# A change to a kernel

A Trainium2 kernel in raw Bass. Each change is traced through the code before it is run; then its result is given, and at the end why.

## The inputs

The reference program's inputs, by name, type and shape:

~~~text
x: float32 [4, 512, 256]
ctx_1024: float32 [4, 512, 256]
g_xattn: float32 [2]
g_ffn: float32 [2]
L0_ffn_gate_w: float32 [32, 256]
L0_ffn_expert_gate: float32 [32, 128, 256]
L0_ffn_expert_up: float32 [32, 128, 256]
L0_ffn_expert_down: float32 [32, 256, 128]
L0_ffn_shared_gate_w: float32 [128, 256]
L0_ffn_shared_up_w: float32 [128, 256]
L0_ffn_shared_down_w: float32 [256, 128]
L1_xattn_w_sim: float32 [768]
L1_xattn_b_sim: float32 [1]
L1_xattn_W_qv: float32 [1024, 256]
L1_xattn_b_qv: float32 [256]
L1_ffn_gate_w: float32 [8, 256]
L1_ffn_gate_bias: float32 [8]
L1_ffn_w1: float32 [8, 256, 256]
L1_ffn_w3: float32 [8, 256, 256]
L1_ffn_w2: float32 [8, 256, 256]
L1_ffn_sw1: float32 [512, 256]
L1_ffn_sw3: float32 [512, 256]
L1_ffn_sw2: float32 [256, 512]
~~~

## The kernel

This version passes the check below. Parts that the changes do not touch are left out, as marked.

~~~python
from contextlib import ExitStack
import concourse.bass as bass
from concourse import mybir
P = 128
BATCH, SEQ, DIM = 4, 512, 256
TOKENS = BATCH * SEQ
TILES = TOKENS // P
TPB = SEQ // P
CH = DIM // P
HEADS, HD = 16, 16
PAIRS = HEADS // 2
BAND = 64
WIN = P + 2 * BAND
# ... lines 14 to 20 left out
EPS = 1e-5
FF = 128
UNITS = TILES * PAIRS
WCOLS = 2 * CH * FF + DIM
E0, TOP0, GROUPS0, TOPG0 = 32, 8, 8, 4
E1, TOP1 = 8, 2
SH0, SH1 = 1, 4
SLOTS = P
BLOCKS = ((TOKENS * TOP0 - E0) // SLOTS + E0, (TOKENS * TOP1 - E1) // SLOTS + E1)
# ... lines 30 to 32 left out
XG_RING, Y_RING, W_RING = 8, 3, 4
FIRST, PFIRST = (0, BLOCKS[0]), (0, PAIRED[0])
ALU = mybir.AluOpType
ACT = mybir.ActivationFunctionType
AX_X = mybir.AxisListType.X
# ... lines 38 to 41 left out
U32 = mybir.dt.uint32
I32 = mybir.dt.int32
RMAX = bass.bass_isa.ReduceOp.max
RADD = bass.bass_isa.ReduceOp.add
# ... lines 46 to 49 left out
def gated_xattn_moe_kernel(nc, x_in, kt_in, v_in, ctx_in, ctxt_in, consts_in, gates_in, rw0_in, w0_in,
                           wsim_in, w1row_in, bsim_in, wqv_in, bqv_in, rw1_in, rbias1_in, w1_in, out):
    ctx = ExitStack()
    with ctx:
        def sb(name, shape, dt, scope=ctx):
            return scope.enter_context(nc.sbuf_tensor(name, shape, dt))
        def sem(name):
            return ctx.enter_context(nc.semaphore(name))
        bank = [ctx.enter_context(nc.psum_tensor(f"bank{i}", [P, 512], F32)) for i in range(8)]
        x = sb("x", [P, TILES, DIM], F32)
        consts = sb("consts", [P, P + 2 + TPB * WIN], F32)
        ident = consts[:, 0:P]
# ... lines 62 to 64 left out
        tg = sb("tg", [P, 4], F32)
        stats = sb("stats", [P, TILES, 6], F32)
        meanvar = sb("meanvar", [P, TILES, 2], F32)
# ... lines 68 to 73 stand in the diff
        kst = sb("kst", [P, PAIRS, KCOLS], F32R, a0)
        kraw = sb("kraw", [P, 2, 896], F32, a0)
        khl0 = sb("khl0", [P, 2, 2, P + WIN], F32R, a0)
# ... lines 77 to 93 left out
        xn = sb("xn", [P, TILES, DIM], F32)
# ... lines 95 to 102 left out
        before = sb("before", [P, P], BF16)
        ones = sb("ones", [P, P], BF16)
        slot_of = sb("slot_of", [P, TILES, 8], U32)
# ... lines 106 to 165 left out
        a1 = ExitStack()
        yg0 = sb("yg0", [P, Y_TILES, TOP0, DIM], F32, a1)
        craw = sb("craw", [P, 2, CH, SEQ], F32, a1)
        traw = sb("traw", [P, 2, TPB, DIM], F32, a1)
        enc = sb("enc", [P, CH, SEQ], F32, a1)
        aenc = sb("aenc", [P, CH, SEQ], F32, a1)
        prob1 = sb("prob1", [P, TPB, SEQ], F32, a1)
        p1t = sb("p1t", [P, TPB, SEQ], F32, a1)
        hq = sb("hq", [P, CH, SEQ], F32, a1)
        prod = sb("prod", [P, CH, SEQ], F32, a1)
        wqv = sb("wqv", [P, 4 * CH, DIM], F32, a1)
        w14 = sb("w14", [P, CH, DIM], F32, a1)
# ... lines 178 to 184 stand in the diff
        nm1 = sb("nm1", [P, TPB], F32, a1)
        den1 = sb("den1", [P, TPB], F32, a1)
# ... lines 187 to 199 stand in the diff
        s_bandf = sem("band_loaded")
        s_gates = sem("gates_loaded")
        s_x = [sem(f"x_loaded{b}") for b in range(BATCH)]
        s_kraw = sem("kraw_loaded")
        s_vraw = [sem(f"vraw_loaded{i}") for i in range(2)]
        s_tg = sem("tanh_ready")
# ... lines 206 to 212 stand in the diff
        s_kst0 = s_yst = [sem(f"stored{g}_") for g in range(4)]
        s_kst = {i: sem(f"k_stacked{i}") for i in (1, 2)}
        s_va = sem("v_parts_act")
# ... lines 216 to 232 left out
        LEFT = {
# ... lines 234 to 236 left out
            "xn": 4,
# ... lines 238 to 269 left out
        class Moe:
            def __init__(self, n):
                self.n = {k: n * v for k, v in LEFT.items()}
                self.rs = sem(f"route_step{n}")
                self.wload = [sem(f"w_loaded_{i}_{n}") for i in range(2)]
# ... lines 275 to 277 left out
                self.xn = own["xn"]
# ... lines 279 to 305 left out
                self.brow = own["brow"]
                self.exp = own["exp"]
                self.rows = own["rows"]
# ... lines 309 to 315 stand in the diff
        s_xtl = sem("slots_copied")
        s_sye = sem("s_y_scaled")
        s_sw = sem("expert_loaded")
        s_xg = [sem(f"gathered_{i}_") for i in range(XG_RING)]
        s_yg = [sem(f"y_gathered_{i}_") for i in range(Y_TILES)]
# ... lines 321 to 339 left out
        def q_transpose(pe, t, h, par, to):
            pe.wait_ge(s_ql, t + 1)
            for j in range(4):
                src = f32(qn[:, par, 4 * h + j].rearrange("p a b -> p (a b)"))
                mm = pe.transpose(to[:, j * P:(j + 1) * P], src, ident)
            mm.then_inc(s_tq, 1)
        def attention_tensor(pe):
# ... lines 347 to 349 left out
            def step(t, k, par, last):
                u = 8 * t + k
                if not last:
# ... lines 353 to 366 left out
                    for hh in range(2):
                        ks = kst[:, k, 128 * t:128 * t + WIN] if isinstance(t, int) else kst[:, k, bass.ds(128 * t, WIN)]
                        mm = pe.matmul(sp[:, hh * WIN:(hh + 1) * WIN], qm[:, par, hh, k, :], ks,
                                       start=False, stop=True, skip_group_check=True)
                    mm.then_inc(s_s, 1)
# ... lines 372 to 374 left out
                if late(u, 3) and not (isinstance(u, int) and u - 3 >= UNITS):
# ... lines 376 to 378 left out
                    for hh in range(2):
                        for kb in range(2):
                            mm = pe.transpose(bank[2 + (k + 1) % 2][:, hh * WIN + kb * P:hh * WIN + kb * P + P],
                                              prob[:, (k + 1) % 4, hh, kb * P:(kb + 1) * P], ident)
                    mm.then_inc(s_pt, 1)
                if late(u, 5):
# ... lines 385 to 393 left out
                    for hh in range(2):
# ... lines 395 to 397 left out
                        for kb in range(2):
# ... lines 399 to 402 left out
                            for part in (pth, ptl):
                                mm = pe.matmul(o, part[:, (k + 3) % 4, hh, kb * P:(kb + 1) * P], vv,
                                               start=(n == 0), stop=(n == 3))
                                n += 1
                    mm.then_inc(s_pv, 1)
# ... lines 408 to 574 left out
        def attention_pool(pool):
# ... lines 576 to 581 left out
            def q_mask(t, par, h):
# ... lines 583 to 586 left out
                for hh in range(2):
                    m = head_mask[:, hh:hh + 1].unsqueeze(2).broadcast_to([P, 4, P])
                    nc.gpsimd.tensor_tensor(qm[:, par, hh, pairs], f32(qst[:, pairs, :]), m, ALU.mult).then_inc(s_qm, 1)
            def x_update(t, h):
                n = 2 * t + h
                pool.wait_ge(s_o, 2 * n + 2)
                nc.gpsimd.tensor_tensor(rdeng[:, h, :], rden[:, h, :], tg[:, 0:1].broadcast_to([P, PAIRS]),
                                        ALU.mult).then_inc(s_rr, 1)
                pool.wait_ge(s_rr, n + 1)
                nc.gpsimd.tensor_tensor(osum[:, h], osum[:, h],
                                        rdeng[:, h, :].unsqueeze(2).broadcast_to([P, PAIRS, HD]),
                                        ALU.mult).then_inc(s_os, 1)
# ... lines 599 to 603 left out
                nc.gpsimd.tensor_tensor(xt, xt, osum[:, h].rearrange("p a b -> p (a b)"), ALU.add).then_inc(s_xa, 1)
# ... lines 605 to 622 left out
            nc.gpsimd.tensor_copy(identb[:, :], ident).then_inc(s_identb, 1)
# ... lines 624 to 628 left out
            for b in range(1, BATCH):
# ... lines 630 to 640 left out
            ln_rsqrt(pool, 1, 0)
            ln_rsqrt(pool, 1, 1)
            x_update(TILES - 1, 1)
            ln_rsqrt(pool, 1, 2)
        def ln_stats(dve, n, b):
# ... lines 646 to 649 left out
            op.then_inc(s_ln[n], 1)
            dve.wait_ge(s_ln[n], 2 * b + 1)
            for t in range(TPB * b, TPB * b + TPB):
                op = nc.vector.bn_aggr(meanvar[:, t, :], stats[:, t, :])
            op.then_inc(s_ln[n], 1)
        def ln_rsqrt(pool, n, b):
            ts = slice(TPB * b, TPB * b + TPB)
            pool.wait_ge(s_ln[n], 2 * b + 2)
# ... lines 658 to 665 stand in the diff
            op.then_inc(ready, 1)
        X_BANKS = ((0, 2), (1, 3), (6, 7), (6, 7))
        def x_transposes(pe, m, b):
            pe.wait_ge(m.xn, m.n["xn"] + b + 1)
            if b == 3:
                pe.wait_ge(m.xl, m.n["xl"] + 2 * b)
            for c in range(CH):
                for j in range(TPB):
                    mm = pe.transpose(bank[X_BANKS[b][c]][:, j * P:(j + 1) * P],
                                      xn[:, TPB * b + j, c * P:(c + 1) * P], ident)
                mm.then_inc(m.tr, 1)
# ... lines 677 to 681 left out
        def x_low(dve, m, b):
            for c in range(CH):
                dve.wait_ge(m.xh, m.n["xh"] + 2 * b + c + 1)
                cols = slice(b * SEQ, (b + 1) * SEQ)
                nc.vector.tensor_tensor(xl[:, c, cols], bank[X_BANKS[b][c]][:, :], f32(xh[:, c, cols]),
                                        ALU.subtract).then_inc(m.xl, 1)
        def moe_tensor(pe, L, m, nb):
# ... lines 689 to 691 left out
            def logits(b):
# ... lines 693 to 698 left out
                for c in range(CH):
                    for wp in range(2):
                        for xp in (xh, xl):
                            mm = pe.matmul(bank[4][0:ne, :], rwhl[:, c, wp * ne:(wp + 1) * ne],
                                           xp[:, c, b * SEQ:(b + 1) * SEQ], start=(n == 0), stop=(n == 7))
                            n += 1
                mm.then_inc(m.lt, 1)
            def logits_by_token(b):
                pe.wait_ge(m.ltc, m.n["ltc"] + b + 1)
                for j in range(TPB):
                    t = TPB * b + j
                    mm = pe.transpose(bank[5][:, t * ne:(t + 1) * ne], lgt[0:ne, b % 2, j * P:(j + 1) * P],
                                      ident[0:ne, 0:ne])
                mm.then_inc(m.lg, 1)
            def gate_up(v, b, par):
# ... lines 714 to 718 left out
                for half, ready in ((0, m.gate), (1, m.up)):
# ... lines 720 to 723 left out
                    for c in range(CH):
                        w = slice((CH * half + c) * FF, (CH * half + c + 1) * FF)
                        for wp, xp in ((wh, xh), (wh, xl), (wl, xh)):
                            mm = pe.matmul(o[:, :], wp[:, par, w], xp[:, c, b * SEQ:(b + 1) * SEQ],
                                           start=(n == 0), stop=(n == 5))
                            n += 1
                    mm.then_inc(ready, 1)
            def down(v, b, par):
                vp = b % 2
                if v == 1:
                    pe.wait_ge(m.xl, m.n["xl"] + 2 * BATCH)
# ... lines 735 to 737 left out
                for j in range(TPB):
                    o = bank[6 + j // 2][:, (j % 2) * DIM:(j % 2 + 1) * DIM]
                    n = 0
                    for hp, wp in ((hidh, wh), (hidh, wl), (hidl, wh)):
                        mm = pe.matmul(o, hp[:, vp, j * P:(j + 1) * P], wp[:, par, 2 * CH * FF:WCOLS],
                                       start=(n == 0), stop=(n == 2))
                        n += 1
                mm.then_inc(m.y, 1)
            def ranks():
# ... lines 747 to 755 left out
                for t in range(TILES):
                    mm = pe.matmul(bank[5][:, 0:ne], ones[:, :], mask[:, t, 0:ne], start=(t == 0),
                                   stop=(t == TILES - 1))
                mm.then_inc(m.rank, 1)
            def table(tiles):
                for t in tiles:
                    pe.wait_ge(m.hots, m.n["hots"] + t + 1)
                    for j in range(top):
                        mm = pe.matmul(bank[5][:, P:P + cols], hot_tok[:, t % 2, :, j], hot_hi[:, t % 2, 0:cols, j],
# ... lines 765 to 814 left out
        def sparse_tensor(pe, L, m):
            first, blocks, halves = FIRST[L], BLOCKS[L], 1 + L
            slot = {}
            def slots_transposed(i):
# ... lines 819 to 821 left out
                for c in range(CH):
                    mm = pe.transpose(bank[i % 2][:, c * P:(c + 1) * P], xg[:, (first + i) % XG_RING, c * P:(c + 1) * P],
                                      ident)
                mm.then_inc(s_xt, 1)
            def gate_up(k):
# ... lines 827 to 830 left out
                for c in range(CH):
                    w = sw[:, bass.ds(slot[i] + u, 1), 0:2 * CH * FF].rearrange("p a (h c f) -> p (a h) c f", h=2, c=CH)
                    mm = pe.matmul(bank[2 + k % 2][:, 0:2 * FF], xgt[:, i % 3, c * P:(c + 1) * P], w[:, :, c, :],
# ... lines 834 to 869 left out
        def moe_scalar(act, L, m, nb, route):
# ... lines 871 to 927 left out
            for v in range(4, 4 * nb):
# ... lines 929 to 931 left out
                if v % 4 == 2 and v // 4 + 1 < nb:
                    weights_hi(v // 4 + 1, (v // 4 + 1) % 2, 16 * ((v // 4 + 1) // 2 + 1))
        def sparse_scalar(act, L, m):
            first, blocks, halves = FIRST[L], BLOCKS[L], 1 + L
            def silu(k):
                act.wait_ge(s_sgate, UNITS + first + k + 1)
                if k >= 2:
                    act.wait_ge(s_sh, UNITS + first + k - 1)
                nc.scalar.activation(ssil[:, k % 2, :], bank[2 + k % 2][:, 0:FF], ACT.Silu).then_inc(s_ssil, 1)
            def y_scaled(i, e):
                q = PFIRST[L] + i // 2
                act.wait_ge(s_sy, UNITS + first + halves * (i + 1))
                if i % 2 == 0 and q >= Y_RING:
                    act.wait_ge(s_yst[q % Y_RING], 64 + 16 * (q // Y_RING))
                nc.scalar.activation(ysb[:, q % Y_RING, i % 2, :], bank[6 + i % 2][:, 0:DIM], ACT.Copy,
                                     scale=xg[:, (first + i) % XG_RING, bass.ds(DIM + e, 1)]).then_inc(s_sye, 1)
            def store(q):
                n = min(2, blocks - 2 * q)
                act.wait_ge(s_sye, first + 2 * q + n)
# ... lines 951 to 954 left out
            for k in range(blocks * halves + 2):
# ... lines 956 to 961 left out
                if scaled:
                    if i % 2 == 0 and i:
                        store(i // 2 - 1)
# ... lines 965 to 971 stand in the diff
            def add(v):
                b = v % 4
                dve.wait_ge(m.y, m.n["y"] + v + 1)
                if v >= 4:
                    dve.wait_ge(m.acc, m.n["acc"] + v - 3)
                for j in range(TPB):
                    t = TPB * b + j
                    op = nc.vector.scalar_tensor_tensor(
                        out=x[:, t, :], in0=bank[6 + j // 2][:, (j % 2) * DIM:(j % 2 + 1) * DIM],
                        scalar=tg[:, 2 + L:3 + L], in1=x[:, t, :], op0=ALU.mult, op1=ALU.add)
                op.then_inc(m.acc, 1)
            def hidden(v):
# ... lines 984 to 988 left out
                nc.vector.tensor_tensor(hid[:, vp], sil[:, vp], bank[2 + vp][:, :], ALU.mult).then_inc(m.h, 1)
# ... lines 990 to 993 left out
            if L == 0:
                ln_norm(dve, n, 0, m.xn)
                ln_norm(dve, n, 1, m.xn)
# ... lines 997 to 999 left out
                                    ALU.subtract).then_inc(m.rlo, 1)
            if L == 0:
                ln_norm(dve, n, 2, m.xn)
# ... lines 1003 to 1008 stand in the diff
            hidden(1)
            x_low(dve, m, 3)
            hidden(2)
            first()
            if L == 0:
                for part in routing:
                    part()
                hidden(3)
                add(0)
                ranked()
                weights()
                add(1)
                hots(range(0, 4))
                add(2)
                hots(range(4, 8))
                add(3)
                hots(range(8, TILES))
                indices()
            else:
                add(0)
                add(1)
                parts = {4: routing[0:1], 5: routing[1:2], 6: routing[2:3], 8: (ranked,), 9: (weights,)}
                for v in range(3, 4 * nb):
# ... lines 1032 to 1036 left out
                    add(v - 1)
# ... lines 1038 to 1044 left out
        def sparse_vector(dve, L, m):
            first, blocks, halves = FIRST[L], BLOCKS[L], 1 + L
            def slots_copied(i):
                if L == 0:
                    dve.wait_ge(s_sw, dve.value_load(needed[0:1, i:i + 1], min_val=16, max_val=16 * E0))
                dve.wait_ge(s_xt, 2 * TILES + first + i + 1)
                if i >= 3:
                    dve.wait_ge(s_sgate, UNITS + first + halves * (i - 2))
                nc.vector.tensor_copy(xgt[:, i % 3, :], bank[i % 2][:, 0:CH * P]).then_inc(s_xtl, 1)
            def hidden(k):
                dve.wait_ge(s_ssil, UNITS + first + k + 1)
                if k >= 2:
                    dve.wait_ge(s_ht, UNITS + first + k - 1)
                nc.vector.tensor_tensor(shid[:, k % 2, :], ssil[:, k % 2, :], bank[2 + k % 2][:, FF:2 * FF],
                                        ALU.mult).then_inc(s_sh, 1)
            def hidden_copied(k):
                dve.wait_ge(s_ht, UNITS + first + k + 1)
                if k >= 2:
                    dve.wait_ge(s_sy, UNITS + first + k - 1)
# ... lines 1064 to 1075 left out
        def moe_pool(pool, L, m, nb):
# ... lines 1077 to 1079 left out
            def tables():
# ... lines 1081 to 1090 left out
                               allow_small_or_imprecise_dtypes=True).then_inc(s_tabs, 1)
                nc.gpsimd.memset(ones[:, :], 1.0)
                pool.wait_ge(s_tabs, 1)
# ... lines 1094 to 1100 stand in the diff
                low(1, 1)
            for v in range(min(8, 4 * nb)):
                if v == 7:
# ... lines 1104 to 1106 left out
            if nb > 3:
                low(3, 1)
        def sparse_pool(pool, L, m):
            pool.wait_ge(m.rows, m.n["rows"] + 16 * (BATCH + 1))
            pool.wait_ge(m.idx, m.n["idx"] + 1)
            first = FIRST[L]
            for i in range(BLOCKS[L]):
                if i >= XG_RING:
                    pool.wait_ge(s_sye, first + i - XG_RING + 1)
                nc.gpsimd.indirect_dma_start(
                    xg[:, (first + i) % XG_RING, 0:ROW[L]], None, rows[L],
                    bass.IndirectOffsetOnAxis(gather_idx[:, i:i + 1], 0)).then_inc(s_xg[(first + i) % XG_RING], 16)
        def y_slots_stored(pool, L, m):
            for r in range(Y_RING):
                pool.wait_ge(s_yst[r], 64 + 16 * len(range(r, PFIRST[L] + PAIRED[L], Y_RING)))
            pool.wait_ge(m.acc, m.n["acc"] + 4 * (SH0, SH1)[L])
        def y_gathered(pool, L, t, first=0, last=TOP0):
            yg = (yg0, yg1)[L]
            if t >= Y_TILES and first == 0:
                pool.wait_ge(s_ysum, TILES * L + t - Y_TILES + 1)
            for j in range(first, min(last, (TOP0, TOP1)[L])):
                nc.gpsimd.indirect_dma_start(
                    yg[:, t % Y_TILES, j, :], None, ybuf[L],
                    bass.IndirectOffsetOnAxis(slot_of[:, t, j:j + 1], 0)).then_inc(s_yg[t % Y_TILES], 16)
        def y_pair_added(dve, L, t):
            top, yg = (TOP0, TOP1)[L], (yg0, yg1)[L]
            n = top
            while n > 2:
                n //= 2
                for tt in (t, t + 1):
# ... lines 1137 to 1141 left out
                    nc.vector.tensor_tensor(yg[:, q, 0:n, :], yg[:, q, 0:n, :], yg[:, q, n:2 * n, :],
                                            ALU.add).then_inc(s_ytree, 1)
            for tt in (t, t + 1):
# ... lines 1145 to 1151 left out
                nc.vector.tensor_tensor(ysum[:, tt % 2, :], yg[:, q, 0, :], yg[:, q, 1, :], ALU.add).then_inc(s_ysum, 1)
            for tt in (t, t + 1):
                dve.wait_ge(s_ysum, TILES * L + tt + 1)
                nc.vector.tensor_tensor(x[:, tt, :], x[:, tt, :], ysum[:, tt % 2, :], ALU.add).then_inc(s_yadd, 1)
# ... lines 1156 to 1158 left out
        def moe_sync(sp, L, m, nb, w_in):
# ... lines 1160 to 1167 left out
            for b in range(BATCH):
                ts = slice(TPB * b, TPB * b + TPB)
                sp.wait_ge(m.xn, m.n["xn"] + b + 1)
                sp.dma_start(by_token[:, ts, 0:DIM], xn[:, ts, :]).then_inc(m.rows, 16)
# ... lines 1172 to 1178 left out
        def expert_load(sp, L, w_in, v):
            if v:
                sp.wait_ge(s_sw, 16 * (E0 * L + v))
            sp.dma_start(sw[:, v % W_RING], w_in[(SH0, SH1)[L] + v]).then_inc(s_sw, 16)
# ... lines 1183 to 1189 left out
        class Chain:
            def __init__(self, eng, s):
                self.eng, self.s, self.n = eng, s, 0
            def __call__(self, op):
                op.then_inc(self.s, 1)
                self.n += 1
                self.eng.wait_ge(self.s, self.n)
# ... lines 1197 to 1271 left out
        def route0_vector(dve, m):
            link = Chain(dve, m.rs)
            sg = sc[:, :, :].rearrange("p t (g k) -> p t g k", g=GROUPS0)
            def first():
                take_logits(dve, m, E0)
            def groups():
                dve.wait_ge(m.ra, m.n["ra"] + 1)
                link(nc.vector.tensor_reduce(gs[:, :, :], sg, AX_X, ALU.add))
            def candidates():
                link(nc.vector.tensor_tensor(msc[:, :, :].rearrange("p t (g k) -> p t g k", g=GROUPS0), sg,
                                             cmp[:, :, :].unsqueeze(3).broadcast_to([P, TILES, GROUPS0, E0 // GROUPS0]),
                                             ALU.mult))
                for t in range(TILES):
                    op = nc.vector.max(top8[:, t, :], msc[:, t, :])
                link(op)
            def chosen():
                for t in range(TILES):
                    op = nc.vector.match_replace(out=rep[:, t, :], in_to_replace=top8[:, t, :], in_values=msc[:, t, :],
                                                 imm_value=-1.0)
                link(op)
                link(nc.vector.tensor_tensor(selw[:, :, :], rep[:, :, :], msc[:, :, :], ALU.not_equal))
                nc.vector.tensor_copy(mask[:, :, :], selw[:, :, :]).then_inc(m.mask, 1)
            def ranked():
                ranks_to_slots(dve, m, link, 0, selw[:, :, :])
            def weights():
                link(nc.vector.tensor_tensor(selw[:, :, :], selw[:, :, :], msc[:, :, :], ALU.mult))
                link(nc.vector.tensor_reduce(rsum[:, :], selw[:, :, :], AX_X, ALU.add))
                link(nc.vector.tensor_scalar(rsum[:, :], rsum[:, :], 1e-12, None, ALU.max))
                link(nc.vector.reciprocal(rrec[:, :], rsum[:, :]))
                link(nc.vector.tensor_scalar(rrec[:, :], rrec[:, :], tg[:, 2:3], None, ALU.mult))
                nc.vector.tensor_tensor(cw[:, :, :], selw[:, :, :], over_experts(rrec[:, :], E0), ALU.mult).then_inc(m.cw, 1)
            def hots(tiles):
                one_hots(dve, m, 0, tiles)
            def indices():
                gather_lists(dve, m, link, 0)
            return first, (groups, *mark_largest(link, TOPG0), candidates, chosen), (ranked, weights, hots, indices)
# ... lines 1308 to 1310 left out
        def route1_vector(dve, m):
            link = Chain(dve, m.rs)
            def first():
                take_logits(dve, m, E1)
                link(nc.vector.tensor_reduce(rmx[:, :], lg[:, :, 0:E1], AX_X, ALU.max))
                link(nc.vector.tensor_tensor(msc[:, :, 0:E1], lg[:, :, 0:E1], over_experts(rmx[:, :], E1), ALU.subtract))
            def softmax():
                dve.wait_ge(m.ra, m.n["ra"] + 1)
                link(nc.vector.tensor_reduce(rsum[:, :], rep[:, :, 0:E1], AX_X, ALU.add))
                link(nc.vector.reciprocal(rrec[:, :], rsum[:, :]))
                link(nc.vector.tensor_tensor(sc[:, :, 0:E1], rep[:, :, 0:E1], over_experts(rrec[:, :], E1), ALU.mult))
                link(nc.vector.tensor_tensor(gs[:, :, :], sc[:, :, 0:E1],
                                             rbias[:, :].unsqueeze(1).broadcast_to([P, TILES, E1]), ALU.add))
            sort, mark = mark_largest(link, TOP1)
            def marked():
                mark()
                nc.vector.tensor_copy(mask[:, :, 0:E1], cmp[:, :, :]).then_inc(m.mask, 1)
            def ranked():
                ranks_to_slots(dve, m, link, 1, cmp[:, :, :])
            def weights():
                link(nc.vector.tensor_tensor(selw[:, :, 0:E1], cmp[:, :, :], sc[:, :, 0:E1], ALU.mult))
                nc.vector.tensor_scalar(cw[:, :, 0:E1], selw[:, :, 0:E1], tg[:, 3:4], None, ALU.mult).then_inc(m.cw, 1)
            def hots(tiles):
                one_hots(dve, m, 1, tiles)
            def indices():
                gather_lists(dve, m, link, 1)
            return first, (softmax, sort, marked), (ranked, weights, hots, indices)
# ... lines 1338 to 1340 left out
        def sync_a1(sp):
            sp.wait_ge(s_sye, BLOCKS[0])
            for b in range(BATCH):
# ... lines 1344 to 1346 left out
                if b >= 2:
                    sp.wait_ge(A["hq"], 2 * (b - 1))
                sp.dma_start(traw[:, b % 2], ctx_in[:, b * TPB:(b + 1) * TPB, :]).then_inc(A[f"ctx{b % 2}"], 16)
                if b == 0:
                    sp.dma_start(rraw[:, :, 0:E1], rw1_in).then_inc(moe[1].rload, 16)
                    sp.dma_start(rbias[:, :], rbias1_in.broadcast_to([P, E1])).then_inc(moe[1].rload, 16)
        def parameters_a1(sp):
# ... lines 1354 to 1356 left out
            sp.dma_start(bqv1[:, :], bqv_in).then_inc(A["par"], 16)
            sp.dma_start(wqv[:, :, :], wqv_in).then_inc(A["wq"], 16)
        def tensor_a1(pe):
            def transposes(b):
                pe.wait_ge(A["xn"], b + 1)
                for c in range(CH):
                    for j in range(TPB):
                        mm = pe.transpose(bank[2 + c][:, j * P:(j + 1) * P], xn[:, TPB * b + j, c * P:(c + 1) * P],
                                          ident)
                    mm.then_inc(A["tr"], 1)
            def scores(b):
                pe.wait_ge(A[f"ctx_t{b % 2}"], 16 * (b // 2 + 1))
                pe.wait_ge(A["a"], 2 * b + 2)
                for j in range(TPB):
                    if 4 * b + j >= 2:
                        pe.wait_ge(A["p"], 4 * b + j - 1)
                    for c in range(CH):
                        mm = pe.matmul(bank[j % 2][:, :], aenc[:, c, j * P:(j + 1) * P], craw[:, b % 2, c, :],
                                       start=(c == 0), stop=(c == CH - 1))
                    mm.then_inc(A["sim"], 1)
            def probs_transposed(b):
# ... lines 1378 to 1380 left out
                for jc in range(TPB):
                    if jc >= 2:
                        pe.wait_ge(A["pth"], 4 * b + jc - 1)
                    for j in range(TPB):
# ... lines 1385 to 1393 stand in the diff
                        mm = pe.matmul(bank[6 + c][:, :], traw[:, b % 2, jc, c * P:(c + 1) * P], p1t[:, jc, :],
# ... lines 1395 to 1405 stand in the diff
                for j0 in (0, 2):
                    for g, f in ((1, hq), (2, prod), (0, enc)):
                        if j0 == 0:
                            if g == 0:
                                pe.wait_ge(A["w14"], b + 1)
                            else:
                                pe.wait_ge(A["hqh" if g == 1 else "prod"], 2 * b + 2)
# ... lines 1413 to 1419 stand in the diff
                            if g == 0:
                                mm.then_inc(A["o"], 1)
            pe.wait_ge(A["par"], 64)
            pe.wait_ge(A["wq"], 16)
            pe.wait_ge(A["one"], 1)
            for b in range(BATCH):
# ... lines 1426 to 1431 stand in the diff
                    pe.wait_ge(A["hbc"], BATCH)
                    x_transposes(pe, moe[1], 0)
                    x_transposes(pe, moe[1], 1)
                output(b)
        def scalar_a1(act):
            def encoder(b):
                for c in range(CH):
                    act.wait_ge(A["tr"], 2 * b + c + 1)
                    nc.scalar.activation(enc[:, c, :], bank[2 + c][:, :], ACT.Copy).then_inc(A["enc"], 1)
# ... lines 1441 to 1445 left out
            def row_exp(b):
                act.wait_ge(A["ngmx"], b + 1)
                nc.scalar.activation(eb[:, :], msim[:, :], ACT.Exp, bias=ngmx1[:, :],
                                     accum_out=ebs[:, :]).then_inc(A["eb"], 1)
# ... lines 1450 to 1453 left out
            def attended_copied(b):
                for c in range(CH):
                    act.wait_ge(A["hq"], 2 * b + c + 1)
                    nc.scalar.activation(hq[:, c, :], bank[6 + c][:, :], ACT.Copy).then_inc(A["hqh"], 1)
            for b in range(BATCH):
                encoder(b)
                softmax(b)
                probs_copied(b)
                row_exp(b)
                attended_copied(b)
# ... lines 1464 to 1470 stand in the diff
                for j in range(TPB):
                    if 4 * b + j:
                        dve.wait_ge(A["r"], 4 * b + j)
                    nc.vector.tensor_tensor_reduce(out=junk[:, :], in0=xn[:, TPB * b + j, :], in1=w1row[:, :], scale=1.0,
                                                   scalar=bsim[:, 0:1], op0=ALU.mult, op1=ALU.add,
                                                   accum_out=rterm[:, j:j + 1]).then_inc(A["r"], 1)
            def encoder(b):
                for c in range(CH):
                    dve.wait_ge(A["enc"], 2 * b + c + 1)
                    nc.vector.tensor_scalar(aenc[:, c, :], bank[2 + c][:, :], wsim[:, 1, c:c + 1], wsim[:, 0, c:c + 1],
                                            ALU.mult, ALU.add).then_inc(A["a"], 1)
            def maximum(b, j):
                dve.wait_ge(A["sim"], 4 * b + j + 1)
                nc.vector.tensor_reduce(nm1[:, j:j + 1], bank[j % 2][:, :], AX_X, ALU.max,
                                        negate=True).then_inc(A["nm"], 1)
            def normalised(b, j):
                dve.wait_ge(A["p"], 4 * b + j + 1)
                nc.vector.reciprocal(rd1[:, j:j + 1], den1[:, j:j + 1]).then_inc(A["rd"], 1)
                dve.wait_ge(A["rd"], 4 * b + j + 1)
                nc.vector.tensor_scalar(prob1[:, j, :], prob1[:, j, :], rd1[:, j:j + 1], None,
                                        ALU.mult).then_inc(A["pn"], 1)
            def row_maxima(b):
                dve.wait_ge(A["nm"], 4 * b + 4)
                dve.wait_ge(A["r"], 4 * b + 4)
                if b:
                    dve.wait_ge(A["eb"], b)
# ... lines 1497 to 1510 stand in the diff
                    nc.vector.tensor_tensor(prod[:, c, :], enc[:, c, :], bank[6 + c][:, :],
# ... lines 1512 to 1518 stand in the diff
                                                        in1=wqv[:, c, :], op0=ALU.mult, op1=ALU.add)
                op.then_inc(A["w14"], 1)
            def residual(b):
                for j in (0, 2, 1, 3):
# ... lines 1523 to 1525 left out
                    nc.vector.scalar_tensor_tensor(out=x[:, t, :], in0=bank[4 + j % 2][:, (j // 2) * DIM:(j // 2 + 1) * DIM], scalar=tg[:, 1:2],
                                                   in1=x[:, t, :], op0=ALU.mult, op1=ALU.add).then_inc(A["x"], 1)
            y_pair_added(dve, 0, 0)
# ... lines 1529 to 1536 stand in the diff
                    residual(b - 1)
                dve.wait_ge(A["xn"], b + 1)
                row_terms(b)
# ... lines 1540 to 1544 left out
                maximum(b, 3)
                row_maxima(b)
                normalised(b, 2)
                normalised(b, 3)
# ... lines 1549 to 1554 stand in the diff
                products(b)
                row_softmax(b)
                weights_by_bar(b)
                if b:
                    ln_norm(dve, 3, b - 1, moe[1].xn)
# ... lines 1560 to 1597 stand in the diff
                if s >= 1:
                    sp.wait_ge(s_klo, s)
                a, b = KPIECES[s]
                sp.dma_start(kraw[:, :, 0:b - a], kt_in[:, :, a:b]).then_inc(s_kraw, 16)
# ... lines 1602 to 1633 left out
            for L, (nb, w_in) in enumerate(((SH0, w0_in), (SH1, w1_in))):
# ... lines 1635 to 1641 left out
                moe_sync(sp, L, m, nb, w_in)
# ... lines 1643 to 1647 left out
            for b in range(BATCH):
                sp.wait_ge(s_yadd, TILES + TPB * (b + 1))
                sp.dma_start(out[:, b * TPB:(b + 1) * TPB, :], x[:, b * TPB:(b + 1) * TPB, :]).then_inc(s_out, 16)
            sp.wait_ge(s_out, 16 * BATCH)
        @block.tensor
        def _(pe):
            attention_tensor(pe)
            moe_tensor(pe, 0, moe[0], SH0)
            sparse_tensor(pe, 0, moe[0])
            tensor_a1(pe)
            moe_tensor(pe, 1, moe[1], SH1)
            sparse_tensor(pe, 1, moe[1])
        @block.scalar
        def _(act):
            attention_scalar(act)
            moe_scalar(act, 0, moe[0], SH0, route0_scalar)
            sparse_scalar(act, 0, moe[0])
            for r in range(Y_RING):
                act.wait_ge(s_yst[r], 64 + 16 * len(range(r, PFIRST[0] + PAIRED[0], Y_RING)))
            scalar_a1(act)
            moe_scalar(act, 1, moe[1], SH1, route1_scalar)
            sparse_scalar(act, 1, moe[1])
# ... lines 1670 to 1681 stand in the diff
        @block.gpsimd
        def _(pool):
            attention_pool(pool)
            moe_pool(pool, 0, moe[0], SH0)
            sparse_pool(pool, 0, moe[0])
            y_slots_stored(pool, 0, moe[0])
            pool_a1(pool)
            moe_pool(pool, 1, moe[1], SH1)
            sparse_pool(pool, 1, moe[1])
            y_slots_stored(pool, 1, moe[1])
            for t in range(TILES):
                y_gathered(pool, 1, t)
# ... lines 1694 to 1738 left out
~~~

## The check

Each version is built for the chip and then run in the instruction-level simulator with its race detector on. The run must end, and the outputs must be finite and agree with the reference within bounds. A version can fail by a data race, a semaphore race, a deadlock, NaN or inf, wrong values, a read of memory that it has not written, or a refusal by the build. The simulator fills memory that was never written with NaN and refuses most reads of bytes that still belong to an earlier tile.

## Change 1, to the kernel above

~~~diff
--- before.py
+++ after.py
@@ -68,6 +68,9 @@
         varp = sb("varp", [P, TILES], F32)
         minus_half = sb("minus_half", [P, TPB], F32)
         rstd = sb("rstd", [P, TILES], F32)
+        root_half = sb("root_half", [P, TPB], F32)
+        root_step = sb("root_step", [P, TPB], F32)
+        root_bits = sb("root_bits", [P, TPB], U32)
         rows = [nc.dram_tensor(f"token_rows{L}", (TOKENS, ROW[L]), F32).ap() for L in range(2)]
         ybuf = [nc.dram_tensor(f"slot_rows{L}", (BLOCKS[L] * SLOTS, DIM), F32).ap() for L in range(2)]
         a0 = ExitStack()
@@ -178,7 +181,7 @@
         wsim = sb("wsim", [P, 2, CH], F32, a1)
         w1row = sb("w1row", [P, DIM], F32, a1)
         bqv1 = sb("bqv1", [1, DIM], F32, a1)
-        ones1 = sb("ones1", [1, P], F32, a1)
+        ones1 = sb("ones1", [P, P], F32, a1)
         bsim = sb("bsim", [P, 1], F32, a1)
         junk = sb("junk", [P, DIM], F32, a1)
         rterm = sb("rterm", [P, TPB], F32, a1)
@@ -187,13 +190,11 @@
         rd1 = sb("rd1", [P, TPB], F32, a1)
         msim = sb("msim", [P, TPB], F32, a1)
         mx1 = sb("mx1", [P, 1], F32, a1)
-        gmx1 = sb("gmx1", [P, 1], F32, a1)
+        nmx1 = sb("nmx1", [1, 1], F32, a1)
         ngmx1 = sb("ngmx1", [P, 1], F32, a1)
         eb = sb("eb", [P, TPB], F32, a1)
         ebs = sb("ebs", [P, 1], F32, a1)
-        ebt = sb("ebt", [P, 1], F32, a1)
         ebr = sb("ebr", [P, 1], F32, a1)
-        batt = sb("batt", [P, TPB], F32, a1)
         hbar = sb("hbar", [P, CH], F32, a1)
         a1.close()
         s_const = sem("const_loaded")
@@ -206,7 +207,8 @@
         s_band = sem("band_ready")
         s_identb = sem("identb_ready")
         s_ln = [sem(f"ln_stats{i}") for i in range(4)]
-        s_lnp = [sem(f"ln_rsqrt{i}") for i in range(4)]
+        s_lnp = [sem(f"ln_rsqrt{i}") for i in range(2)]
+        s_root = sem("ln_root_step")
         s_fill = sem("pool_filled")
         s_khi = sem("k_hi")
         s_klo = sem("k_lo")
@@ -309,7 +311,7 @@
         moe = [Moe(0), Moe(1)]
         A = {n: sem("a1_" + n) for n in (
             "par", "wq", "ctx_t0", "ctx_t1", "ctx0", "ctx1", "xn", "tr", "enc", "a", "r", "sim", "nm", "p", "rd", "pn", "pt", "pth",
-            "msim", "mx", "gmx", "ngmx", "eb", "ebt", "ebr", "batt", "hb", "hbc", "w14", "hq", "hqh", "prod", "o", "x",
+            "msim", "mx", "mxt", "nmx", "gmx", "ngmx", "eb", "ebr", "hb", "hbc", "w14", "hq", "hqh", "prod", "o", "x",
             "one")}
         s_out = sem("out_stored")
         s_tabs = sem("tables_filled")
@@ -658,8 +660,20 @@
             nc.gpsimd.tensor_scalar(varp[:, ts], meanvar[:, ts, 1], EPS, None, ALU.add).then_inc(s_lnp[n], 1)
             pool.wait_ge(s_lnp[n], 2 * b + 1)
             nc.gpsimd.tensor_tensor(rstd[:, ts], varp[:, ts], minus_half[:, :], ALU.pow).then_inc(s_lnp[n], 1)
+        def ln_root(link, b):
+            ts = slice(TPB * b, TPB * b + TPB)
+            r = rstd[:, ts]
+            link(nc.vector.tensor_scalar(varp[:, ts], meanvar[:, ts, 1], EPS, None, ALU.add))
+            nc.vector.tensor_scalar(root_half[:, :], varp[:, ts], -0.5, None, ALU.mult)
+            link(nc.vector.tensor_scalar(root_bits[:, :], varp[:, ts].bitcast(U32), 1, None, ALU.logical_shift_right))
+            link(nc.vector.tensor_scalar(r.bitcast(U32), root_bits[:, :], -1.0, float(0x5F3759DF), ALU.mult, ALU.add))
+            for _ in range(3):
+                link(nc.vector.tensor_tensor(root_step[:, :], root_half[:, :], r, ALU.mult))
+                link(nc.vector.tensor_tensor(root_step[:, :], root_step[:, :], r, ALU.mult))
+                link(nc.vector.scalar_tensor_tensor(out=r, in0=root_step[:, :], scalar=1.5, in1=r, op0=ALU.add, op1=ALU.mult))
         def ln_norm(dve, n, b, ready):
-            dve.wait_ge(s_lnp[n], 2 * b + 2)
+            if n < 2:
+                dve.wait_ge(s_lnp[n], 2 * b + 2)
             for t in range(TPB * b, TPB * b + TPB):
                 op = nc.vector.tensor_scalar(xn[:, t, :], x[:, t, :], meanvar[:, t, 0:1], rstd[:, t:t + 1],
                                              ALU.subtract, ALU.mult)
@@ -965,7 +979,7 @@
                     y_scaled(i, e)
             for q in range((blocks - 1) // 2, PAIRED[L]):
                 store(q)
-        def moe_vector(dve, L, m, nb, first, routing, tables):
+        def moe_vector(dve, L, m, nb, root, first, routing, tables):
             n = 1 + 2 * L
             ne = (E0, E1)[L]
             ranked, weights, hots, indices = tables
@@ -1003,6 +1017,9 @@
                 x_low(dve, m, 1)
                 dve.wait_ge(s_xa, 2 * TILES)
             ln_stats(dve, n, 3)
+            if L == 1:
+                dve.wait_ge(s_ln[n], 2 * BATCH)
+                ln_root(root, 3)
             x_low(dve, m, 2)
             ln_norm(dve, n, 3, m.xn)
             hidden(0)
@@ -1094,7 +1111,8 @@
                 nc.gpsimd.tensor_scalar(before[:, :], iota_lo[:, :, 0], part_id[:, 0:1], None,
                                         ALU.is_gt).then_inc(s_tabs, 1)
             low(0, 0)
-            ln_rsqrt(pool, 1 + 2 * L, 3)
+            if L == 0:
+                ln_rsqrt(pool, 1, 3)
             if L == 0:
                 tables()
             if nb > 1:
@@ -1385,9 +1403,18 @@
                         mm = pe.transpose(bank[4 + jc % 2][:, j * P:(j + 1) * P], prob1[:, j, jc * P:(jc + 1) * P],
                                           ident)
                     mm.then_inc(A["pt"], 1)
+            def maxima_transposed(b):
+                pe.wait_ge(A["mx"], b + 1)
+                pe.transpose(bank[2][0:1, P:2 * P], mx1[:, 0:1], ident).then_inc(A["mxt"], 1)
+            def maximum_spread(b):
+                pe.wait_ge(A["nmx"], b + 1)
+                pe.matmul(bank[2][:, CH + 1:CH + 2], ones1[0:1, :], nmx1[0:1, 0:1], start=True,
+                          stop=True).then_inc(A["gmx"], 1)
             def attended(b):
                 pe.wait_ge(A[f"ctx{b % 2}"], 16 * (b // 2 + 1))
                 for c in range(CH):
+                    if c:
+                        maximum_spread(b)
                     for jc in range(TPB):
                         if c == 0:
                             pe.wait_ge(A["pth"], 4 * b + jc + 1)
@@ -1395,11 +1422,11 @@
                                        start=(jc == 0), stop=(jc == TPB - 1))
                     mm.then_inc(A["hq"], 1)
             def context_bar(b):
-                pe.wait_ge(A["batt"], b + 1)
-                pe.wait_ge(A["enc"], 2 * b + 2)
+                pe.wait_ge(A["eb"], b + 1)
+                pe.matmul(bank[2][:, CH:CH + 1], ones1[:, :], ebs[:, 0:1], start=True, stop=True)
                 for c in range(CH):
                     for j in range(TPB):
-                        mm = pe.matmul(bank[2][:, c:c + 1], xn[:, TPB * b + j, c * P:(c + 1) * P], batt[:, j:j + 1],
+                        mm = pe.matmul(bank[2][:, c:c + 1], xn[:, TPB * b + j, c * P:(c + 1) * P], eb[:, j:j + 1],
                                        start=(j == 0), stop=(j == TPB - 1))
                 mm.then_inc(A["hb"], 1)
             def output(b):
@@ -1413,7 +1440,7 @@
                         for j in (j0, j0 + 1):
                             o = bank[4 + j % 2][:, (j // 2) * DIM:(j // 2 + 1) * DIM]
                             if g == 1:
-                                pe.matmul(o, ones1[:, :], bqv1[:, :], start=True, stop=False)
+                                pe.matmul(o, ones1[0:1, :], bqv1[:, :], start=True, stop=False)
                             for c in range(CH):
                                 w = w14[:, c, :] if g == 0 else wqv[:, CH * g + c, :]
                                 mm = pe.matmul(o, f[:, c, j * P:(j + 1) * P], w, start=False, stop=(g == 0 and c == CH - 1))
@@ -1426,6 +1453,7 @@
                 transposes(b)
                 scores(b)
                 probs_transposed(b)
+                maxima_transposed(b)
                 attended(b)
                 context_bar(b)
                 if b == BATCH - 1:
@@ -1464,7 +1492,7 @@
                 if b == BATCH - 1:
                     x_high(act, moe[1], 0)
                     x_high(act, moe[1], 1)
-        def vector_a1(dve):
+        def vector_a1(dve, root):
             def row_terms(b):
                 if b:
                     dve.wait_ge(A["msim"], b)
@@ -1497,14 +1525,15 @@
                 nc.vector.tensor_tensor(msim[:, :], rterm[:, :], nm1[:, :], ALU.subtract).then_inc(A["msim"], 1)
                 dve.wait_ge(A["msim"], b + 1)
                 nc.vector.tensor_reduce(mx1[:, :], msim[:, :], AX_X, ALU.max).then_inc(A["mx"], 1)
+            def largest(b):
+                dve.wait_ge(A["mxt"], b + 1)
+                nc.vector.tensor_reduce(nmx1[:, :], bank[2][0:1, P:2 * P], AX_X, ALU.max, negate=True).then_inc(A["nmx"], 1)
             def negated_maximum(b):
                 dve.wait_ge(A["gmx"], b + 1)
-                nc.vector.tensor_scalar(ngmx1[:, :], gmx1[:, :], -1.0, None, ALU.mult).then_inc(A["ngmx"], 1)
+                nc.vector.tensor_copy(ngmx1[:, :], bank[2][:, CH + 1:CH + 2]).then_inc(A["ngmx"], 1)
             def row_softmax(b):
-                dve.wait_ge(A["ebt"], b + 1)
-                nc.vector.reciprocal(ebr[:, :], ebt[:, :]).then_inc(A["ebr"], 1)
-                dve.wait_ge(A["ebr"], b + 1)
-                nc.vector.tensor_scalar(batt[:, :], eb[:, :], ebr[:, 0:1], None, ALU.mult).then_inc(A["batt"], 1)
+                dve.wait_ge(A["hb"], b + 1)
+                nc.vector.reciprocal(ebr[:, :], bank[2][:, CH:CH + 1]).then_inc(A["ebr"], 1)
             def products(b):
                 for c in range(CH):
                     dve.wait_ge(A["hqh"], 2 * b + c + 1)
@@ -1512,7 +1541,8 @@
                                             ALU.mult).then_inc(A["prod"], 1)
             def weights_by_bar(b):
                 dve.wait_ge(A["hb"], b + 1)
-                nc.vector.tensor_copy(hbar[:, :], bank[2][:, 0:CH]).then_inc(A["hbc"], 1)
+                dve.wait_ge(A["ebr"], b + 1)
+                nc.vector.tensor_scalar(hbar[:, :], bank[2][:, 0:CH], ebr[:, 0:1], None, ALU.mult).then_inc(A["hbc"], 1)
                 dve.wait_ge(A["hbc"], b + 1)
                 for c in range(CH):
                     op = nc.vector.scalar_tensor_tensor(out=w14[:, c, :], in0=wqv[:, 3 * CH + c, :], scalar=hbar[:, c:c + 1],
@@ -1529,8 +1559,10 @@
             y_pair_added(dve, 0, 2)
             stats_of_summed(dve, 0)
             nc.vector.memset(ones1[:, :], 1.0).then_inc(A["one"], 1)
+            dve.wait_ge(s_ln[2], 2)
+            ln_root(root, 0)
+            ln_norm(dve, 2, 0, A["xn"])
             dve.wait_ge(A["par"], 64)
-            ln_norm(dve, 2, 0, A["xn"])
             for b in range(BATCH):
                 encoder(b)
                 if b:
@@ -1549,6 +1581,10 @@
                 if b:
                     dve.wait_ge(A["x"], 4 * b)
                     ln_stats(dve, 3, b - 1)
+                largest(b)
+                if b:
+                    dve.wait_ge(s_ln[3], 2 * b)
+                    ln_root(root, b - 1)
                 negated_maximum(b)
                 if b + 1 < BATCH:
                     y_pair_added(dve, 0, 4 * b + 4)
@@ -1560,38 +1596,16 @@
                 if b + 1 < BATCH:
                     y_pair_added(dve, 0, 4 * b + 6)
                     stats_of_summed(dve, b + 1)
+                    dve.wait_ge(s_ln[2], 2 * b + 4)
+                    ln_root(root, b + 1)
                     ln_norm(dve, 2, b + 1, A["xn"])
                 else:
                     x_low(dve, moe[1], 0)
                     x_low(dve, moe[1], 1)
             residual(BATCH - 1)
         def pool_a1(pool):
-            def row_max(b):
-                pool.wait_ge(A["mx"], b + 1)
-                nc.gpsimd.partition_all_reduce(gmx1[:, :], mx1[:, :], P, RMAX).then_inc(A["gmx"], 1)
-            def row_sum(b):
-                pool.wait_ge(A["eb"], b + 1)
-                nc.gpsimd.partition_all_reduce(ebt[:, :], ebs[:, :], P, RADD).then_inc(A["ebt"], 1)
-            for t in range(TPB):
+            for t in range(TILES):
                 y_gathered(pool, 0, t)
-            y_gathered(pool, 0, TPB, 0, 6)
-            for b in range(BATCH):
-                t = TPB * (b + 1)
-                ln_rsqrt(pool, 2, b)
-                if b + 1 < BATCH:
-                    y_gathered(pool, 0, t, 6, 8)
-                    y_gathered(pool, 0, t + 1)
-                row_max(b)
-                if b + 1 < BATCH:
-                    y_gathered(pool, 0, t + 2, 0, 6)
-                if b:
-                    ln_rsqrt(pool, 3, b - 1)
-                row_sum(b)
-                if b + 1 < BATCH:
-                    y_gathered(pool, 0, t + 2, 6, 8)
-                    y_gathered(pool, 0, t + 3)
-                if b + 2 < BATCH:
-                    y_gathered(pool, 0, t + 4, 0, 6)
         @block.sync
         def _(sp):
             def load_keys(s):
@@ -1670,12 +1684,13 @@
         @block.vector
         def _(dve):
             attention_vector(dve)
-            moe_vector(dve, 0, moe[0], SH0, *route0_vector(dve, moe[0]))
+            root = Chain(dve, s_root)
+            moe_vector(dve, 0, moe[0], SH0, root, *route0_vector(dve, moe[0]))
             sparse_vector(dve, 0, moe[0])
             dve.wait_ge(moe[0].rows, moe[0].n["rows"] + 16 * (BATCH + 1))
-            vector_a1(dve)
+            vector_a1(dve, root)
             dve.wait_ge(A["x"], TILES)
-            moe_vector(dve, 1, moe[1], SH1, *route1_vector(dve, moe[1]))
+            moe_vector(dve, 1, moe[1], SH1, root, *route1_vector(dve, moe[1]))
             sparse_vector(dve, 1, moe[1])
             for t in range(0, TILES, 2):
                 y_pair_added(dve, 1, t)
~~~

### Trace

1. Diff hunks in order.
- New `root_half`, `root_step` (F32) and `root_bits` (U32), 16 bytes per partition each.
- `ones1` becomes [P, P]. `gmx1`, `ebt`, `batt` go and `nmx1` [1,1] comes.
- `s_lnp` shrinks to two and `s_root` is new. In `A`, `ebt`, `batt` leave and `mxt`, `nmx` enter.
- `ln_root` is new on Vector. `ln_norm` waits on `s_lnp` only for n < 2.
- `moe_vector` takes `root` and runs `ln_root(root, 3)` for L = 1. `moe_pool` keeps `ln_rsqrt(pool, 1, 3)` for L = 0 only.
- PE gains `maxima_transposed` (bank 2, partition 0, columns 128:256) and `maximum_spread` (bank 2, column 3). `context_bar` adds column 2 and uses unnormalised `eb`.
- Vector gains `largest`. `negated_maximum` and `row_softmax` now read bank 2, and `weights_by_bar`, which already read it, now scales by `ebr`.
- `pool_a1` only gathers.

2. Space and operands. Bytes per partition of `ones1` stay 512, because a [1, P] tensor already reserves them on all partitions. The persistent growth is three 16-byte rows. The total cannot be formed from the printed lines; growth is small. The semaphore count falls by one: minus 2, plus 1, then minus 2 plus 2.

3. `ln_root` arithmetic. With v = 1, bits are 0x3F800000 and half is 0x1FC00000. `root_bits` times -1 plus 0x5F3759DF gives about 0x3F7759DF, or 0.966. The Vector engine computes this in FP32, exact only below 2^24, so does the rounding spoil it? A value near 1.06e9 rounds to a multiple of 64 and the magic number to a multiple of 128. That moves the seed by about 1e-5 relative. Each Newton trip computes r(1.5 - 0.5 v r²). Errors go about 3.4e-2, 1.7e-3, 5e-6, then rounding level. The shift works on raw bits, with integer views on both sides. Values are close to the old `pow`.

4. `ln_root` ordering. `link` counts 3 + 9 = 12 per call, and eight calls (four n = 2, three in the loop for n = 3, one in `moe_vector`) reach 96. Each link waits for its own count. `root_half` is written with no increment. Is it visible to the first Newton product? Two linked Vector instructions follow it in the strict FIFO queue and are waited for, and the next one reads it. Closed by the waits inside the two following `link` calls.

5. Statistics before `ln_root`. For block 0 the wait is `s_ln[2]` ≥ 2, which is 2b+2. For block b+1 it is 2b+4. For n = 3, block b-1, it is 2b: at b = 1 this is 2, at b = 3 it is 6. In `moe_vector` it is 8. All equal the final `bn_aggr` increment of that block. The body of `stats_of_summed` is left out, but its old consumer `ln_rsqrt(pool, 2, b)` waited on the same 2b+2.

6. Shared `varp`, `rstd`, `meanvar`. Pool touches them now only for n ≤ 1. Vector waited `s_lnp[1]` ≥ 2b+2 in each `ln_norm(dve, 1, b)`, so Pool's accesses are complete before `ln_root`. `ln_norm(3, b-1)` reads slice b-1 before `ln_root(root, b+1)` touches slice b+1, so no value is lost.

7. Bank 2 at b = 0. `transposes` fills it, ACT copies it and Vector makes `aenc` from it. `maxima_transposed` waits `mx` ≥ 1. `mx` comes after `encoder` on Vector, and PE has already waited `a` ≥ 2, each of which needed `enc`. So no reader is left, and the removed `enc` wait in `context_bar` is implied by this. The transpose has lhs [128,1], identity [128,128], output [1,128]: legal.

8. `largest` reads after `mxt` ≥ 1 while PE may be in `attended` c = 0, on bank 6. Before c = 1, PE waits `nmx` ≥ 1 and writes column 3. `negated_maximum` reads after `gmx`. Could `context_bar` write bank 2 while that read runs? It waits `eb` ≥ 1; `row_exp` waited `ngmx` ≥ 1, which is that read's own increment. No collision of two engines in this bank.

9. Accumulation in `context_bar`. Column 2 is a single start/stop matmul, then column 0 over four j, then column 1. A later start clears bits over the bank but not data, and every earlier group is finished. `hb` follows the last matmul. Column 2 is the sum over all partitions because `ones1` is all ones on 128 rows. `hbar` = Σ eb·xn / Σ eb, equal to the old form.

10. Bank 2 reuse. Next trip, `transposes(b+1)` waits `xn` ≥ b+2, produced by `ln_norm(2, b+1)` after Vector's linked `hbar` read (`hbc` waited). At b = 3, `x_transposes` follows `hbc` ≥ 4. The `ebr` read of column 2 was waited by `ebr` ≥ b+1 before `hbar`.

11. Small-buffer reuse. `mx1`: Vector waited `mxt` before its next write. `nmx1`: waited `gmx`. `ngmx1` and `msim`: `row_maxima` waits `eb` ≥ b. `eb`, `ebs`: `row_exp(b+1)` needs `ngmx` ≥ b+2, hence `gmx` from PE after `context_bar(b)`. Ordered.

12. `ones1` partitions 1..127 are newly written. Could they alias live layer-0 data? The memset follows `y_pair_added(dve, 0, 0)` and `(0, 2)`, whose gathers come after `y_slots_stored`, so layer 0's blocks are done. PE waits `one` ≥ 1 before any use.

13. Deadlock at b = 0: Vector finishes `row_maxima` and the `normalised` calls, and PE finishes the probability transposes and emits `mxt`. `largest` runs, PE ends c = 0 and spreads, ACT reaches `row_exp` after `probs_copied`, then copies `hq`. `attended` c = 0 does not need `attended_copied(b)`. For b = 1, `A["x"]` ≥ 4 comes from `residual(0)`, earlier on Vector. No cycle.

14. Pool's lost waits. `ln_rsqrt`, `mx` and `eb` waits are gone, so Pool may run ahead. Gathers still wait `s_ysum` ≥ t - Y_TILES + 1 before reusing a slot. `sparse_pool` waits `rows` and `idx`. In `moe_pool` for L = 1, `low(1, 1)` no longer follows `s_ln[3]` ≥ 8. The waits in `low` and the scopes of its buffers are left out; nothing printed shows an unordered write.

15. Moved `par` wait: `ln_norm(2, 0)` uses no parameter, and `encoder(0)`, which reads `wsim`, still comes after it.

16. Weighing. No printed line gives a fault. The riskiest new access is the column 2/3 traffic in bank 2, closed by `pe.wait_ge(A["eb"], b + 1)`. The remaining doubts are Pool's earlier entry to layer 1 and the integer immediate of the shift. The forecast is a pass.

Verdict before the run: it passes the check (chance of passing: 79 in 100).

### Result

The version passed the check. It also gave the right result on a Trainium2 chip.

## Why change 1 passed

A near version failed with a data race:

~~~text
PsumBankConflict: PSUM bank conflict (core 0): DVE READ(bank2) and the earlier PE WRITE(bank2) both use PSUM bank 2, partitions 0-31, and nothing orders them: the earlier instruction is PE instruction #3390 and engine DVE is only synchronized with PE instructions through #3382.
Prior Instruction I-9844 :  PE Matmult out=[dt.float32@bank2_set+1:[[512, 128], [1, 1]]] in=[dt.float32@eb_set+3:[[4, 128], [1, 1]], dt.float32@xn_set+896:[[4096, 128], [1, 128]]] start_tensor_calc=False stop_tensor_calc=True tile_size=(128, 128) tile_position=(0, 0)  update:S[a1_hb]++1
[cut]
~~~

From that version to this one:

~~~diff
--- before.py
+++ after.py
@@ -312,5 +312,5 @@
         A = {n: sem("a1_" + n) for n in (
             "par", "wq", "ctx_t0", "ctx_t1", "ctx0", "ctx1", "xn", "tr", "enc", "a", "r", "sim", "nm", "p", "rd", "pn", "pt", "pth",
-            "msim", "mx", "mxt", "nmx", "gmx", "ngmx", "eb", "ebt", "ebr", "hb", "hbc", "w14", "hq", "hqh", "prod", "o", "x",
+            "msim", "mx", "mxt", "nmx", "gmx", "ngmx", "eb", "ebr", "hb", "hbc", "w14", "hq", "hqh", "prod", "o", "x",
             "one")}
         s_out = sem("out_stored")
@@ -1424,5 +1424,5 @@
             def context_bar(b):
                 pe.wait_ge(A["eb"], b + 1)
-                pe.matmul(bank[2][:, CH:CH + 1], ones1[:, :], ebs[:, 0:1], start=True, stop=True).then_inc(A["ebt"], 1)
+                pe.matmul(bank[2][:, CH:CH + 1], ones1[:, :], ebs[:, 0:1], start=True, stop=True)
                 for c in range(CH):
                     for j in range(TPB):
@@ -1533,5 +1533,5 @@
                 nc.vector.tensor_copy(ngmx1[:, :], bank[2][:, CH + 1:CH + 2]).then_inc(A["ngmx"], 1)
             def row_softmax(b):
-                dve.wait_ge(A["ebt"], b + 1)
+                dve.wait_ge(A["hb"], b + 1)
                 nc.vector.reciprocal(ebr[:, :], bank[2][:, CH:CH + 1]).then_inc(A["ebr"], 1)
             def products(b):
~~~

The place most easily broken is bank 2 in `context_bar`. The `ones1` by `ebs` matmul writes column 2, then CH x TPB = 8 more matmuls write columns 0 and 1 of the same bank. Column 2 is finished early, but the bank is still being written.

In the near version the first matmul carried `.then_inc(A["ebt"], 1)` and `row_softmax` waited on `ebt`. The message fits: Vector is synchronized through PE #3382, likely that matmul, and the conflicting write is #3390, exactly 8 later. I-9844 writes `bank2_set+1` from `xn_set+896` (tile 3, c = 1, so b = 0) and updates `a1_hb`. The Vector instruction is not named in the cut text; it is likely the `reciprocal` of `bank[2][:, CH:CH + 1]`.

Here `row_softmax` has `dve.wait_ge(A["hb"], b + 1)`, and `hb` is raised by the last matmul, so the reciprocal follows all nine. The earlier read, by `negated_maximum`, is kept clear because PE waits `eb`, which needs `ngmx`. The next trip's writes wait for `xn`, after the `hbar` read.

The deciding rule is in the message and in the Trainium skill's PSUM page: two engines must be ordered per bank and 32-partition quadrant, even on disjoint columns.

The trace in hindsight. Steps 8 to 10 decided it, but with a gap. Step 8 closes with "No collision of two engines in this bank" after treating only `largest` and `negated_maximum`. Step 9 notes that `hb` follows the last matmul, yet no step quotes the `hb` wait in `row_softmax`, the line the near version lacked. Step 16 credits `pe.wait_ge(A["eb"], b + 1)`, which guards the earlier read.

Recounted: 12 links per call, 8 calls, 96; waits of 2, 4, 6 and 8 on `s_ln[3]` before `ln_root`.

Steps 5 and 14 touch left-out bodies (`stats_of_summed`, `low`). The pass settles, for this build, Pool's earlier entry to layer 1 and the shift immediate; the chip run separately gave the right result.

To carry over. When several matmuls to different columns of one PSUM bank run in a row and a Vector read of one column is added, check that its wait is on the last matmul to that bank, not on the one that wrote the column read.
